# A change to a kernel

A Trainium2 kernel in raw Bass. Each change is traced through the code before it is run; then its result is given, and at the end why.

## The inputs

From the reference program:

~~~python
kernel_name = 'mk_recurrent_d1_jaxref_r8_5a8500'
~~~

The reference program's inputs, by name, type and shape:

~~~text
L0_attn_x: float32 [16, 512, 128]
L0_attn_time_maa_k: float32 [128]
L0_attn_time_maa_v: float32 [128]
L0_attn_time_maa_r: float32 [128]
L0_attn_time_decay: float32 [16]
L0_attn_time_faaaa: float32 [16]
L0_attn_Wr: float32 [128, 128]
L0_attn_br: float32 [128]
L0_attn_Wk: float32 [128, 128]
L0_attn_bk: float32 [128]
L0_attn_Wv: float32 [128, 128]
L0_attn_bv: float32 [128]
L0_attn_Wo: float32 [128, 128]
L0_attn_bo: float32 [128]
L0_ffn_gate_W: float32 [8, 128]
L0_ffn_w1_e: float32 [8, 128, 512]
L0_ffn_w3_e: float32 [8, 128, 512]
L0_ffn_w2_e: float32 [8, 512, 128]
L0_ffn_w1_s: float32 [8, 128, 64]
L0_ffn_w3_s: float32 [8, 128, 64]
L0_ffn_w2_s: float32 [8, 64, 128]
~~~

## The kernel

This version passes the check below. Parts that the changes do not touch are left out, as marked.

~~~python
from contextlib import ExitStack
import numpy as np
import concourse.bass as bass
from concourse import mybir
F32, F16, I32 = mybir.dt.float32, mybir.dt.float16, mybir.dt.int32
ALU = mybir.AluOpType
ACT = mybir.ActivationFunctionType
AX = mybir.AxisListType.X
P = 128
HEADS, HD = 16, 8
Q = 32
CH = P // Q
HPG = Q // HD
SEQ = 512
TPS = SEQ // P
EXPERTS, WIDTH = 8, 512
FC = WIDTH // P
EW = 3 * WIDTH
UNIT = 256
XS = SEQ + 2
SW = 2.0 ** 8
SA = 2.0 ** 8
SS = 2.0 ** 4
SY = 2.0 ** 6
CONST = {}
def constants(routed):
# ... lines 27 to 46 left out
    for name, a in parts.items():
        a = np.asarray(a, np.float32)
        CONST[name] = (at, a.shape[1])
        at += a.shape[1]
        out.append(a)
    return np.concatenate(out, 1)
def build(nc, nb, x, decay, per_head, maa, wT, bias, bias_rows, gateT, w1e, w3e, w2e, w1s, w3s, w2s, const, out):
    NTOK = nb * SEQ
    NT = NTOK // P
    SHARED = NTOK // UNIT
    ROUTED = 2 * NTOK // UNIT + EXPERTS - 1
    NU = SHARED + ROUTED
    NG = nb // 4
    NA = TPS * NG
    TPU = UNIT // P
    NTHR = NTOK // UNIT
    rows_in = nc.dram_tensor("sorted_rows", (ROUTED * UNIT, P), F32, kind="Internal").ap()
    rows_out = nc.dram_tensor("sorted_results", (ROUTED * UNIT, P), F32, kind="Internal").ap()
    ctx = ExitStack()
    with ctx:
        def sb(name, shape, dt=F32):
            return ctx.enter_context(nc.sbuf_tensor(name, shape, dt))
        def carve(*regions):
            left = [[r, 0] for r in regions]
            def take(shape, dt=F32):
                n = int(np.prod(shape[1:]))
                words = n if dt != F16 else n // 2
                for r in left:
                    if r[1] + words <= r[0].shape[1]:
                        v = r[0][:, r[1]:r[1] + words]
                        r[1] += words
                        break
                else:
                    raise ValueError("no room")
                if dt != F32:
                    v = v.bitcast(dt)
                names = "abc"[:len(shape) - 1]
                if len(names) > 1:
                    v = v.rearrange(f"p ({' '.join(names)}) -> p {' '.join(names)}", **dict(zip(names, shape[1:])))
                return v
            return take
        sems, waited = {}, {}
        def sem(name):
            if name not in sems:
                sems[name] = ctx.enter_context(nc.semaphore(name))
            return sems[name]
        def done(instruction, name, n=1):
            instruction.then_inc(sem(name), n)
        def wait(eng, name, n):
            key = (str(eng.engine), name)
            if n > waited.get(key, 0):
                waited[key] = n
                eng.wait_ge(sem(name), n)
        cst = sb("cst", [P, const.shape[1]])
        def C(name):
            at, n = CONST[name]
            return cst[:, at:at + n]
# ... lines 104 to 109 left out
        stage = sb("stage", [P, 2, EW])
        ffn = sb("ffn", [P, NT, P])
        before = sb("before", [P, P], F16)
        ones16 = sb("ones16", [P, P], F16)
# ... lines 114 to 121 left out
        psum = [ctx.enter_context(nc.psum_tensor(f"bank{i}", [P, 512], F32)) for i in range(8)]
        NXB = 3
# ... lines 124 to 132 left out
        NYB = 3
        ybuf = sb("ybuf", [P, NYB, TPU, P])
        take = carve(ffn[:, NT // 2:, :].rearrange("p a b -> p (a b)"))
        lg = take([P, NT, EXPERTS])
        ta = take([P, NT, EXPERTS])
# ... lines 138 to 142 left out
        zsum = sb("zsum", [P, NT])
        gates = [sb(f"gates{k}", [P, NT]) for k in range(2)]
        incl = take([P, EXPERTS, NT])
        posn = take([P, NT, EXPERTS])
# ... lines 147 to 198 left out
        NUM = 3
# ... lines 200 to 207 left out
        yl = take([P, 2, 512], F16)
        picked = [take([P, 2, 4, P]) for k in range(2)]
        xin = take([P, 2, 4, P])
        mo = take([P, 2, 4, P])
        gt = take([P, 2, 512])
        res = take([P, 2, 512])
# ... lines 214 to 216 left out
        block = ctx.enter_context(nc.Block())
        pe, act, dve, pool, sp = {}, {}, {}, {}, {}
        V, A, T, G = nc.vector, nc.scalar, nc.tensor, nc.gpsimd
        def rep(ap, n):
            return ap.unsqueeze(2).to_broadcast([ap.shape[0], ap.shape[1], n])
        def rep_mid(ap, n):
            return ap.unsqueeze(1).to_broadcast([ap.shape[0], n, ap.shape[1]])
        def sp_start():
            for b in range(nb):
                done(nc.sync.dma_start(rows[:, b * TPS:(b + 1) * TPS, :], x_rows[b]), f"x_in{b}", 16)
                if b == 0:
                    done(nc.sync.dma_start(cst[:, :], const), "const_in", 16)
                    done(nc.sync.dma_start(gate32[:, :], gateT), "gate_in", 16)
                    for dst, src in ((dec, decay), (hdc, per_head), (mx, maa), (w32, wT), (brk, bias)):
                        done(nc.sync.dma_start(dst[:], src), "small_in", 16)
        def expert_of(k):
            return (k - 1) % (EXPERTS + 1)
        def sp_weights(k):
            s, e = k % 2, expert_of(k)
            if k >= 2:
                wait(nc.sync, "w_lo", k - 1)
            w1, w3, w2 = (w1s, w3s, w2s) if e == EXPERTS else (w1e[e], w3e[e], w2e[e])
            for i, w in enumerate((w1, w3, w2)):
                dst = stage[:, s, i * WIDTH:(i + 1) * WIDTH]
                if e == EXPERTS and i < 2:
                    w = w.rearrange("n d f -> d n f")
                    dst = dst.rearrange("p (n f) -> p n f", n=8)
                elif i == 2:
                    w = (w.rearrange("n f d -> (n f) d") if e == EXPERTS else w).rearrange("(c p) d -> p c d", p=P)
                    dst = dst.rearrange("p (c d) -> p c d", d=P)
                done(nc.sync.dma_start(dst, w), f"w_in{s}", 16)
        def sp_zero():
            wait(nc.sync, "zeros", 1)
            n = ROUTED * UNIT
            z = zero_rows
            flat = rows_in.rearrange("(p a) d -> p (a d)", p=P)
            width, at = flat.shape[1], 0
            while at < width:
                k = min(z.shape[1], width - at)
                done(nc.sync.dma_start(flat[:, at:at + k], z[:, 0:k]), "zeroed", 16)
                at += k
        zero_rows = ffn[:, 0:NT // 2, :].rearrange("p a b -> p (a b)")
        zero_dmas = -(-ROUTED * UNIT // (NT // 2 * P))
        def dve_prologue():
            done(V.memset(ffn[:, 0:NT // 2, :], 0.0), "zeros")
            wait(V, "const_in", 16)
            done(V.tensor_copy(before[:, :], C("before")), "tri")
            done(V.memset(ones16[:, :], 1.0), "tri")
            wait(V, "gate_in", 16)
            done(V.tensor_scalar(gate32[:, :], gate32[:, :], SW, None, ALU.mult), "gate_s")
            wait(V, "gate_s", 1)
            done(V.tensor_copy(gateh[:, :], gate32[:, :]), "gate_s")
            wait(V, "gate_s", 2)
            done(V.tensor_tensor(gatel[:, :], gate32[:, :], gateh[:, :], ALU.subtract), "gate_s")
        def pool_prologue():
            for t in (xh, xl):
                for b in range(nb):
                    done(G.memset(t[:, b * XS:b * XS + 2], 0.0), "zero_cols")
        def dve_stats(b):
            wait(V, f"x_in{b}", 16)
            for t in range(b * TPS, (b + 1) * TPS):
                done(V.bn_stats(stats[:, t, :], rows[:, t, :]), "bn")
            wait(V, "bn", (b + 1) * TPS)
            for t in range(b * TPS, (b + 1) * TPS):
                done(V.bn_aggr(mv[:, t, :], stats[:, t, :]), "mv")
            wait(V, "mv", (b + 1) * TPS)
            done(V.tensor_scalar(vare[:, b * TPS:(b + 1) * TPS], mv[:, b * TPS:(b + 1) * TPS, 1], 1e-5, None,
                                 ALU.add), "vare")
        def act_std(b):
            wait(A, "vare", b + 1)
            done(A.activation(std[:, b * TPS:(b + 1) * TPS], vare[:, b * TPS:(b + 1) * TPS], ACT.Sqrt), "std")
        def dve_norm(b):
            wait(V, "std", b + 1)
            done(V.reciprocal(rstd[:, b * TPS:(b + 1) * TPS], std[:, b * TPS:(b + 1) * TPS]), "rstd")
            wait(V, "rstd", b + 1)
            for t in range(b * TPS, (b + 1) * TPS):
                done(V.tensor_scalar(rows[:, t, :], rows[:, t, :], mv[:, t, 0:1], rstd[:, t:t + 1],
                                     ALU.subtract, ALU.mult), "normed")
        def pe_flip(b):
            wait(T, "const_in", 16)
            wait(T, "normed", (b + 1) * TPS)
            if b >= 4:
                wait(T, "x_lo", b - 3)
            for t in range(TPS):
                i = T.transpose(psum[b % 4][:, t * P:(t + 1) * P], rows[:, b * TPS + t, :], C("ident"))
            done(i, "flipped")
        def act_flip(b):
            wait(A, "flipped", b + 1)
            done(A.copy(xh[:, b * XS + 2:(b + 1) * XS], psum[b % 4][:, :]), "x_hi")
        def dve_flip(b):
            wait(V, "x_hi", b + 1)
            done(V.tensor_tensor(xl[:, b * XS + 2:(b + 1) * XS], psum[b % 4][:, :], xh[:, b * XS + 2:(b + 1) * XS],
                                 ALU.subtract), "x_lo")
        def pe_gate(b):
            wait(T, "gate_s", 3)
            wait(T, "x_lo", b + 1)
            for t in range(TPS):
                at = b * XS + 2 + t * P
                o = psum[7][:, (b * TPS + t) * EXPERTS:(b * TPS + t + 1) * EXPERTS]
                T.matmul(o, xh[:, at:at + P], gateh[:, :], start=True, stop=False)
                T.matmul(o, xh[:, at:at + P], gatel[:, :], start=False, stop=False)
                i = T.matmul(o, xl[:, at:at + P], gateh[:, :], start=False, stop=True)
            done(i, "logits")
        def act_split_w(k):
            s, e = k % 2, expert_of(k)
            wait(A, "w_scaled", k + 1)
            done(A.copy(wh[:, e * EW:(e + 1) * EW], stage[:, s, :]), "w_hi")
        def pool_split_w(k):
            s, e = k % 2, expert_of(k)
            wait(G, f"w_in{s}", 48 * (k // 2 + 1))
            done(G.tensor_scalar(stage[:, s, :], stage[:, s, :], SW, None, ALU.mult), "w_scaled")
            wait(G, "w_scaled", k + 1)
            wait(G, "w_hi", k + 1)
            done(G.tensor_tensor(wl[:, e * EW:(e + 1) * EW], stage[:, s, :], wh[:, e * EW:(e + 1) * EW],
                                 ALU.subtract), "w_lo")
        def dve_route():
            n = [0]
            def link(i):
                n[0] += 1
                done(i, "route")
                wait(V, "route", n[0])
# ... lines 338 to 341 left out
            for k in range(2):
                link(V.tensor_reduce(top[k][:, :], cur[:, :, :], AX, ALU.max))
                link(V.tensor_tensor(ta[:, :, :], cur[:, :, :], rep(top[k][:, :], EXPERTS), ALU.is_equal))
                link(V.tensor_tensor(ta[:, :, :], ta[:, :, :], rank, ALU.mult))
                link(V.tensor_reduce(tc_[:, :], ta[:, :, :], AX, ALU.max))
                link(V.tensor_tensor(oh[k][:, :, :], rep(tc_[:, :], EXPERTS), rank, ALU.is_equal))
                if k == 0:
                    link(V.scalar_tensor_tensor(tb[:, :, :], oh[0][:, :, :], -3e38, lg[:, :, :], ALU.mult, ALU.add))
                    cur = tb
            link(V.tensor_tensor(chosen[:, :, :], oh[0][:, :, :], oh[1][:, :, :], ALU.add))
            done(V.tensor_tensor(ta[:, :, :], lg[:, :, :], rep(top[0][:, :], EXPERTS), ALU.subtract), "shifted")
            done(V.tensor_tensor(tc_[:, :], top[1][:, :], top[0][:, :], ALU.subtract), "shifted")
            wait(V, "counts", 1)
            for e in range(EXPERTS):
                i = V.tensor_tensor_scan(
                    incl[:, e, :], C("ones").to_broadcast([P, NT]),
                    psum[1][:, 0:NT * EXPERTS].rearrange("p (t e) -> p e t", e=EXPERTS)[:, e, :],
                    0.0, ALU.mult, ALU.add)
                done(i, "scanned")
            wait(V, "scanned", EXPERTS)
            link(V.tensor_tensor(over[:, :, :], rep(incl[:, :, NT - 1], NTHR),
                                 rep_mid(C("units")[:, 0:NTHR], EXPERTS), ALU.is_gt))
            link(V.tensor_reduce(room[:, :], over[:, :, :], AX, ALU.add))
            link(V.tensor_scalar(room[:, :], room[:, :], float(UNIT), None, ALU.mult))
            link(V.tensor_tensor_scan(ends[:, :], C("ones").to_broadcast([P, EXPERTS]), room[:, :], 0.0,
                                      ALU.mult, ALU.add))
            link(V.tensor_tensor(begins[:, :], ends[:, :], room[:, :], ALU.subtract))
            link(V.tensor_tensor(eun[:, :, 1:EXPERTS], rep(C("units")[:, 0:ROUTED], EXPERTS - 1),
                                 rep_mid(begins[:, 1:EXPERTS], ROUTED), ALU.is_ge))
            link(V.tensor_reduce(eidf[:, :], eun[:, :, 1:EXPERTS], AX, ALU.add))
            done(V.tensor_copy(eid[:, :], eidf[:, :]), "unit_experts")
            tot = psum[1][:, 0:NT * EXPERTS].rearrange("p (t e) -> p t e", e=EXPERTS)
            cum = psum[0][:, 0:NT * EXPERTS].rearrange("p (t e) -> p t e", e=EXPERTS)
            link(V.tensor_tensor(posn[:, :, :], incl[:, :, :].rearrange("p e t -> p t e"), tot, ALU.subtract))
            link(V.tensor_tensor(posn[:, :, :], posn[:, :, :], cum, ALU.add))
            link(V.tensor_tensor(posn[:, :, :], posn[:, :, :], rep_mid(begins[:, :], NT), ALU.add))
            for k in range(2):
                link(V.tensor_tensor(tb[:, :, :], posn[:, :, :], oh[k][:, :, :], ALU.mult))
                link(V.tensor_reduce(posf[:, :], tb[:, :, :], AX, ALU.add))
                done(V.tensor_copy(pos[k][:, :], posf[:, :]), "places")
                wait(V, "places", k + 1)
            wait(V, "exps", 2)
            link(V.tensor_reduce(zsum[:, :], ta[:, :, :], AX, ALU.add))
            link(V.reciprocal(zsum[:, :], zsum[:, :]))
            done(V.tensor_scalar(gates[0][:, :], zsum[:, :], 0.5, None, ALU.mult), "gates")
            wait(V, "gates", 1)
            done(V.tensor_tensor(gates[1][:, :], tc_[:, :], gates[0][:, :], ALU.mult), "gates")
        def act_route():
            wait(A, "shifted", 2)
            done(A.activation(ta[:, :, :], ta[:, :, :], ACT.Exp, scale=1.0 / SW), "exps")
            done(A.activation(tc_[:, :], tc_[:, :], ACT.Exp, scale=1.0 / SW), "exps")
        ROUTE_CHOSEN = 1 + 5 * 2 + 1 + 1
        def pe_route():
            wait(T, "tri", 2)
            wait(T, "route", ROUTE_CHOSEN)
            m = chosen[:, :, :].rearrange("p t e -> p (t e)")
            T.matmul(psum[0][:, 0:NT * EXPERTS], before[:, :], m, start=True, stop=True)
            done(T.matmul(psum[1][:, 0:NT * EXPERTS], ones16[:, :], m, start=True, stop=True), "counts")
        def pool_scatter():
            wait(G, "places", 2)
            wait(G, "normed", NT)
            wait(G, "zeroed", 16 * zero_dmas)
            for t in range(NT):
                for k in range(2):
                    done(G.indirect_dma_start(rows_in, bass.IndirectOffsetOnAxis(pos[k][:, t:t + 1], 0),
                                              rows[:, t, :], None), "scattered", 16)
        def routed(v):
            return v >= SHARED
        def sp_sorted(v):
            r = v - SHARED
            wait(nc.sync, "scattered", 16 * 2 * NT)
            if r >= NXB:
                wait(nc.sync, "s_flipped", r - NXB + 1)
            done(nc.sync.dma_start(srows[:, r % NXB, :, :],
                                   rows_in[r * UNIT:(r + 1) * UNIT, :].rearrange("(t p) d -> p t d", p=P)),
                 f"s_in{r % NXB}", 16)
        def pe_sorted(v):
            r = v - SHARED
            wait(T, f"s_in{r % NXB}", 16 * (r // NXB + 1))
            if r == 0:
                wait(T, "route", ROUTE_CHOSEN)
            if r >= 2:
                wait(T, "s_lo", r - 1)
            for t in range(TPU):
                i = T.transpose(psum[6 + r % 2][:, t * P:(t + 1) * P], srows[:, r % NXB, t, :], C("ident"))
            done(i, "s_flipped")
        def act_sorted(v):
            r = v - SHARED
            wait(A, "s_flipped", r + 1)
            if r >= NXB:
                wait(A, "up", 2 * (v - NXB + 1))
            done(A.copy(sxh[:, r % NXB, :], psum[6 + r % 2][:, 0:UNIT]), "s_hi")
        def dve_sorted(v):
            r = v - SHARED
            wait(V, "s_hi", r + 1)
            done(V.tensor_tensor(sxl[:, r % NXB, :], psum[6 + r % 2][:, 0:UNIT], sxh[:, r % NXB, :],
                                 ALU.subtract), "s_lo")
        expert_at = {}
        def weights(v, part, c):
            at = part * WIDTH + c * P
            if not routed(v):
                at += EXPERTS * EW
                return wh[:, at:at + P], wl[:, at:at + P]
            d = bass.ds(expert_at[v] + at, P)
            return wh[:, d], wl[:, d]
        def pe_up(v, h):
# ... lines 448 to 451 left out
            if routed(v):
                if h == 0:
                    wait(T, "w_lo", EXPERTS + 1)
                    wait(T, "unit_experts", 1)
                    expert_at[v] = T.value_load(eid[0:1, v - SHARED:v - SHARED + 1], min_val=0,
                                                max_val=EXPERTS - 1) * EW
                r = v - SHARED
                wait(T, "s_lo", r + 1)
                mh, ml = sxh[:, r % NXB, :], sxl[:, r % NXB, :]
            else:
                at = v * UNIT // SEQ * XS + 2 + v * UNIT % SEQ
                mh, ml = xh[:, at:at + UNIT], xl[:, at:at + UNIT]
# ... lines 464 to 473 left out
        def act_up(v, h):
            i = 2 * v + h
            wait(A, "up", i + 1)
            if i == 0:
                wait(A, "aconst_ready", 1)
            if i >= 2:
                wait(A, "gated", i - 1)
            done(A.activation(sg[:, i % 2, :], psum[2 * (i % 2)][:, :], ACT.Silu, scale=1.0 / SW), "silu")
        def dve_up(v, h):
            i = 2 * v + h
            wait(V, "silu", i + 1)
            if i >= 2:
                wait(V, "gu_lo", i - 1)
            done(V.tensor_tensor(gu[:, i % 2, :], sg[:, i % 2, :], psum[2 * (i % 2) + 1][:, :], ALU.mult), "gated")
        def act_split(v, h):
            i = 2 * v + h
            wait(A, "gated", i + 1)
            if v >= 2:
                wait(A, "down", v - 1)
            done(A.copy(guh[:, v % 2, h * 2 * UNIT:(h + 1) * 2 * UNIT], gu[:, i % 2, :]), "gu_hi")
        def dve_split(v, h):
            i = 2 * v + h
            wait(V, "gu_hi", i + 1)
            s = slice(h * 2 * UNIT, (h + 1) * 2 * UNIT)
            done(V.tensor_tensor(gul[:, v % 2, s], gu[:, i % 2, :], guh[:, v % 2, s], ALU.subtract), "gu_lo")
        def pe_down(v):
            wait(T, "gu_lo", 2 * v + 2)
            if v >= 2:
                wait(T, "y_out", v - 1)
            for c in range(FC):
                a, b = weights(v, 2, c)
                for t in range(TPU):
                    o = psum[4 + v % 2][:, t * P:(t + 1) * P]
                    s = slice(c * UNIT + t * P, c * UNIT + (t + 1) * P)
                    T.matmul(o, guh[:, v % 2, s], a, start=(c == 0 and t == 0), stop=False)
                    T.matmul(o, guh[:, v % 2, s], b, start=False, stop=False)
                    k = T.matmul(o, gul[:, v % 2, s], a, start=False,
                                 stop=(c == FC - 1 and t == TPU - 1))
            done(k, "down")
        def act_down(v):
            wait(A, "down", v + 1)
            src = psum[4 + v % 2][:, 0:UNIT]
            if not routed(v):
                if v == 0:
                    wait(A, "zeroed", 16 * zero_dmas)
                done(A.mul(ffn[:, v * TPU:(v + 1) * TPU, :].rearrange("p t d -> p (t d)"), src,
                           0.5 / 8 / SW / SW), "y_out")
            else:
                r = v - SHARED
                if r >= NYB:
                    wait(A, f"y_stored{r % NYB}", 16 * (r // NYB))
                done(A.mul(ybuf[:, r % NYB, :, :].rearrange("p t d -> p (t d)"), src, 1.0 / SW / SW), "y_out")
        def sp_down(v):
            r = v - SHARED
            if r >= 0:
                wait(nc.sync, "y_out", v + 1)
                done(nc.sync.dma_start(rows_out[r * UNIT:(r + 1) * UNIT, :].rearrange("(t p) d -> p t d", p=P),
                                       ybuf[:, r % NYB, :, :]), f"y_stored{r % NYB}", 16)
        def act_aconst():
            wait(A, "small_in", 80)
            done(A.activation(rate[:, :], dec[:, :], ACT.Exp), "rates")
            done(A.activation(rates[:, :], hdc[:, 0:HEADS], ACT.Exp), "rates")
            wait(A, "rates", 5)
            done(A.activation(wmat[:, :, :], wtmp[:, :, :], ACT.Exp, scale=-1.0), "decays")
            done(A.activation(wk[:, :].rearrange("p (h n) -> p h n", n=HD), rep(rates[:, :], HD), ACT.Exp,
                              scale=C("to_end")), "decays")
            done(A.activation(wb0[:, :], C("step"), ACT.Exp, scale=nrate[:, :]), "decays")
            done(A.activation(ws[:, :], rate[:, :], ACT.Exp, scale=-float(Q)), "decays")
        def dve_aconst():
            n = [0]
            def link(i):
                n[0] += 1
                done(i, "aconst")
                wait(V, "aconst", n[0])
# ... lines 548 to 552 left out
            link(V.tensor_scalar(nrate[:, :], rate[:, :], -1.0, None, ALU.mult))
            done(V.tensor_tensor(wtmp[:, :, :], rep(rates[:, :], Q), rep_mid(C("gap"), HEADS), ALU.mult), "rates")
            wait(V, "decays", 4)
            link(V.tensor_tensor(wmat[:, :, :], wmat[:, :, :], rep_mid(C("later"), HEADS), ALU.mult))
            link(V.tensor_tensor(wtmp[:, :, :], rep(hdc[:, HEADS:2 * HEADS], Q), rep_mid(C("same"), HEADS), ALU.mult))
            link(V.tensor_tensor(wmat[:, :, :], wmat[:, :, :], wtmp[:, :, :], ALU.add))
            link(V.tensor_scalar(wb[:, :], wb0[:, :], SY / SS / SW, None, ALU.mult))
            link(V.tensor_scalar(omx[:, :], mx[:, :], -1.0, 1.0, ALU.mult, ALU.add))
            for i in range(3):
                link(V.tensor_scalar(ws32[:, i, :], w32[:, i, :], omx[:, i:i + 1], SW, ALU.mult, ALU.mult))
# ... lines 563 to 573 left out
            link(V.scalar_tensor_tensor(brw[0:2, :], brl[0:2, :], C("ident")[0:2, 1:2], bro[0:2, :],
                                        ALU.mult, ALU.add))
            link(V.tensor_copy(f2[:, :], C("first2")))
            done(V.tensor_copy(f2y[:, :], C("first2y")), "aconst_ready")
        def dve_state0():
            wait(V, "down", NU)
            done(V.memset(st[:, :, :, :], 0.0), "ready")
        def sp_bias():
            for i in range(2):
                done(nc.sync.dma_start(bro[i:i + 1, :], bias_rows), "bias_in", 16)
        def where(u):
            return u // NG, u % NG
        def cols(t, g, shift):
            def of(tt):
                v = t[:, 4 * g * XS:4 * (g + 1) * XS].rearrange("p (b s) -> p b s", s=XS)
                return v[:, :, 2 + tt * P - shift:2 + (tt + 1) * P - shift]
            return of
        KV, PR, PK, PO = (0, 1), 2, 3, 4
        proj_order = []
        def prow(u, k):
            return proj_order.index((u, k))
        def pe_proj(u, k):
            tt, g = where(u)
            n = prow(u, k)
            o = psum[n % 2]
            if n >= 2:
                wait(T, "proj_free", n - 1)
            if u == 0 and k == 0:
                wait(T, "ready", 1)
                wait(T, "zero_cols", 2 * nb)
                wait(T, "aconst_ready", 1)
            if k not in KV:
                i = 0
                for shift in range(2):
                    mh, ml = cols(xh, g, shift)(tt), cols(xl, g, shift)(tt)
                    wsl = 3 * shift + k - PR
                    for a, m in ((wph, mh), (wph, ml), (wpl, mh)):
                        j = T.matmul(o[:, :], a[:, wsl, :], m, start=(i == 0), stop=(i == 5))
                        i += 1
            else:
                for s in range(2):
                    b = 2 * k + s
# ... lines 616 to 618 left out
                    for shift in range(2):
                        ch, cl = cols(xh, g, shift)(tt)[:, b, :], cols(xl, g, shift)(tt)[:, b, :]
                        for a, m in ((ch, wph), (ch, wpl), (cl, wph)):
                            j = T.matmul(oo, a, m[:, 3 * shift + 1:3 * shift + 3, :].rearrange("p a d -> p (a d)"),
# ... lines 623 to 625 left out
        def act_proj(u, k):
# ... lines 627 to 632 left out
            if k in KV:
# ... lines 634 to 636 left out
                done(A.copy(kth[:, s, 2 * k:2 * k + 2, :], kt[:, k, :, :]), "kt_hi")
            else:
                i = k - PR
                done(A.activation((rh, kh)[i][:, s, :], o[:, :], ACT.Identity, bias=brs[:, i:i + 1]), "proj_hi")
        def dve_proj1(u, k):
            n = prow(u, k)
            if k in KV:
                wait(V, "proj", n + 1)
                if u >= 1:
                    wait(V, "kt_lo", 2 * u + k - 1)
                v3 = psum[n % 2][:, :].rearrange("p (s c) -> p s c", s=2)
                done(V.tensor_tensor(kt[:, k, :, :], v3[:, :, 0:P], rep_mid(wk[:, :], 2), ALU.mult), "kdec")
        def dve_proj2(u, k):
# ... lines 650 to 652 left out
            if k in KV:
# ... lines 654 to 658 left out
                done(V.tensor_tensor(ktl[:, s, b, :], kt[:, k, :, :], kth[:, s, b, :], ALU.subtract),
                     "kt_lo")
            else:
                i = k - PR
                hi, lo = ((rh, rl), (kh, kl))[i]
                done(V.scalar_tensor_tensor(lo[:, s, :], o[:, :], brs[:, i:i + 1], hi[:, s, :],
                                            ALU.add, ALU.subtract), "proj_free")
        def act_mask(u, half):
            s = u % 2
            src, dst = ((rh, rmh), (rl, rml))[half]
            wait(A, "proj_free", prow(u, PR) + 1)
            for q in range(HPG):
                done(A.mul(dst[:, s, q, :], src[:, s, :], C("slot")[:, q:q + 1]), "rmask")
        def of_step(j):
            return j // 4, j % 4, j // 4 % NG
        def last_step(j):
            u, c, _ = of_step(j)
            return j - 1 if c else 4 * (u - NG) + 3
        def version(j):
            u, c, _ = of_step(j)
            return (4 * where(u)[0] + c) % 2
        def pe_inter(j):
            u, c, g = of_step(j)
            if c == 0 and u >= 1:
                wait(T, "yint", u)
            wait(T, "state_lo", j + 1)
            wait(T, "proj_free", prow(u, PR) + 1)
            for b in range(4):
                o = psum[7][:, b * P + c * Q:b * P + (c + 1) * Q]
                S = slice(b * P, (b + 1) * P)
                R = slice(b * P + c * Q, b * P + (c + 1) * Q)
# ... lines 690 to 693 left out
        def pe_update(j):
            u, c, g = of_step(j)
            wait(T, "kt_lo", 2 * u + 2)
            if j >= 1:
                wait(T, "um", j)
            R = slice(c * Q, (c + 1) * Q)
            for b in range(4):
                o = psum[6][:, b * P:(b + 1) * P]
                T.matmul(o, kth[R, u % 2, b, :], vh[R, u % 2, b, :], start=True, stop=False)
                T.matmul(o, kth[R, u % 2, b, :], vl[R, u % 2, b, :], start=False, stop=False)
                k = T.matmul(o, ktl[R, u % 2, b, :], vh[R, u % 2, b, :], start=False, stop=True)
            done(k, "upd")
        def dve_update(j):
            wait(V, "upd", j + 1)
            if j >= NUM:
                wait(V, "state", j - NUM + 1)
            done(V.tensor_tensor(um[:, j % NUM, :].rearrange("p (b d) -> p b d", b=4),
                                 psum[6][:, :].rearrange("p (b d) -> p b d", b=4),
                                 rep_mid(C("head"), 4), ALU.mult), "um")
        def dve_state(j):
            u, c, g = of_step(j)
            wait(V, "um", j + 1)
            if last_step(j) >= 0:
                wait(V, "state", last_step(j) + 1)
                wait(V, "state_lo", last_step(j) + 1)
            a = version(j)
            done(V.scalar_tensor_tensor(st[:, g, 1 - a, :], st[:, g, a, :], ws[:, 0:1], um[:, j % NUM, :],
                                        ALU.mult, ALU.add), "state")
        def act_state(j):
            u, c, g = of_step(j)
            if last_step(j) >= 0:
                wait(A, "state", last_step(j) + 1)
            else:
                wait(A, "ready", 1)
            if j >= 2:
                wait(A, "inter", j - 1)
            done(A.copy(sh[:, j % 2, :], st[:, g, version(j), :]), "state_hi")
        def pool_state(j):
            u, c, g = of_step(j)
            wait(G, "state_hi", j + 1)
            done(G.tensor_tensor(sl[:, j % 2, :], st[:, g, version(j), :], sh[:, j % 2, :], ALU.subtract),
                 "state_lo")
        def pe_local_av(u, b):
            i, s = 4 * u + b, u % 2
            n, (vu, vb) = i - 1, divmod(i - 1, 4)
            vs = vu % 2
            for g in range(CH):
                if u < NA:
                    if g == 0:
                        wait(T, "rmask", 8 * (u + 1))
                        wait(T, "proj_free", prow(u, PK) + 1)
                        if i >= 2:
                            wait(T, "a_dec", i - 1)
                    R = slice(g * Q, (g + 1) * Q)
                    wait(T, "local", 4 * i + g)
                    for n3, (ka, ra) in enumerate(((kh, rmh), (kh, rml), (kl, rmh))):
                        for c in range(CH):
                            X = slice(b * P + c * Q, b * P + (c + 1) * Q)
                            k = T.matmul(psum[2 + i % 2][c * Q:(c + 1) * Q, g * P:(g + 1) * P],
                                         ka[R, s, X], ra[R, s, :, X], start=(n3 == 0), stop=(n3 == 2))
                    done(k, "local")
                if n >= 0:
                    c = g
                    if c == 0:
                        wait(T, "a_lo", n + 1)
                        if n >= 2:
                            wait(T, "ysel", 3 * (n - 1))
                    R = slice(c * Q, (c + 1) * Q)
                    wait(T, "av", 4 * n + c)
                    for n3, (va, aa) in enumerate(((vh, ah), (vl, ah), (vh, al))):
                        for m in range(CH):
                            M, N = slice(m * Q, (m + 1) * Q), slice(m * P, (m + 1) * P)
                            k = T.matmul(psum[4 + n % 2][M, c * P:(c + 1) * P],
                                         va[R, vs, vb, M], aa[R, n % 2, N], start=(n3 == 0), stop=(n3 == 2))
                    done(k, "av")
        def dve_local1(u, b):
            i = 4 * u + b
            wait(V, "local", 4 * (i + 1))
            if i >= 2:
                wait(V, "a_lo", i - 1)
            done(V.tensor_tensor(a32[:, i % 2, :], psum[2 + i % 2][:, :],
                                 wmat[:, :, :].rearrange("p h i -> p (h i)"), ALU.mult), "a_dec")
        def act_local(u, b):
            i = 4 * u + b
            wait(A, "a_dec", i + 1)
            if i >= 2:
                wait(A, "av", 4 * (i - 1))
            done(A.copy(ah[:, i % 2, :], a32[:, i % 2, :]), "a_hi")
        def dve_local2(u, b):
            i = 4 * u + b
            wait(V, "a_hi", i + 1)
            done(V.tensor_tensor(al[:, i % 2, :], a32[:, i % 2, :], ah[:, i % 2, :], ALU.subtract), "a_lo")
        def act_av(u, b):
            i = 4 * u + b
            wait(A, "av", 4 * (i + 1))
            if u >= 2:
                wait(A, "y32", u - 1)
            y4 = psum[4 + i % 2][:, :].rearrange("p (c q i) -> p c q i", c=CH, q=HPG)
            done(A.mul(yacc[:, u % 2, b, :].rearrange("p (c i) -> p c i", c=CH), y4[:, :, 0, :],
                       C("slot_y")[:, 0:1]), "ysel0")
        def dve_av(u, b):
            i = 4 * u + b
            wait(V, "ysel0", i + 1)
            y4 = psum[4 + i % 2][:, :].rearrange("p (c q i) -> p c q i", c=CH, q=HPG)
            acc = yacc[:, u % 2, b, :].rearrange("p (c i) -> p c i", c=CH)
            for q in range(1, HPG):
                m = C("slot_y")[:, q:q + 1]
                if q > 1:
                    wait(V, "ysel", 3 * i + q - 1)
                done(V.scalar_tensor_tensor(acc, y4[:, :, q, :], m, acc, ALU.mult, ALU.add), "ysel")
        def dve_join1(u):
            s = u % 2
            wait(V, "inter", 4 * (u + 1))
            done(V.tensor_tensor(yint[:, s, :].rearrange("p (a i) -> p a i", i=Q),
                                 psum[7][:, :].rearrange("p (a i) -> p a i", i=Q),
                                 rep_mid(wb[:, :], 16), ALU.mult), "yint")
        def dve_join2(u):
            s = u % 2
            wait(V, "yint", u + 1)
            wait(V, "ysel", 12 * (u + 1))
            if u >= 2:
                wait(V, "y_lo", u - 1)
            done(V.tensor_tensor(y32[:, s, :], yint[:, s, :], yacc[:, s, :, :].rearrange("p b d -> p (b d)"),
                                 ALU.add), "y32")
        def act_join(u):
            s = u % 2
            wait(A, "y32", u + 1)
            if u >= 2:
                wait(A, "proj", prow(u - 2, PO) + 1)
            done(A.copy(yh[:, s, :], y32[:, s, :]), "y_hi")
        def dve_join3(u):
            s = u % 2
            wait(V, "y_hi", u + 1)
            done(V.tensor_tensor(yl[:, s, :], y32[:, s, :], yh[:, s, :], ALU.subtract), "y_lo")
        def pe_out(u):
            s, n = u % 2, prow(u, PO)
            wait(T, "y_lo", u + 1)
            wait(T, "proj_free", n - 1)
            for b in range(4):
                o = psum[n % 2][:, b * P:(b + 1) * P]
                D = slice(b * P, (b + 1) * P)
                T.matmul(o, f2y[:, :], brw[:, 2 * P:3 * P], start=True, stop=False)
                T.matmul(o, yh[:, s, D], wph[:, 6, :], start=False, stop=False)
                T.matmul(o, yh[:, s, D], wpl[:, 6, :], start=False, stop=False)
                k = T.matmul(o, yl[:, s, D], wph[:, 6, :], start=False, stop=True)
            done(k, "proj")
        def tile(u, b):
            tt, g = where(u)
            return (4 * g + b) * TPS + tt
        def sp_fetch(u):
            tt, g = where(u)
            wait(nc.sync, "down", NU)
            if u >= 2:
                wait(nc.sync, "res", u - 1)
            done(nc.sync.dma_start(xin[:, u % 2, :, :], x_unit[g, tt]), f"x_again{u % 2}", 16)
        def pool_fetch(u, b):
            if u == 0 and b == 0:
                wait(G, "down", NU)
                for i in range(NYB):
                    wait(G, f"y_stored{i}", 16 * len(range(i, ROUTED, NYB)))
            if u >= 2:
                wait(G, "moe", 8 * (u - 1))
            t = tile(u, b)
            for k in range(2):
                done(G.indirect_dma_start(picked[k][:, u % 2, b, :], None, rows_out,
                                          bass.IndirectOffsetOnAxis(pos[k][:, t:t + 1], 0)),
                     f"picked{u % 2}", 16)
        def dve_moe(u):
            s = u % 2
            wait(V, f"picked{s}", 16 * 8 * (u // 2 + 1))
            wait(V, "y_out", SHARED)
            wait(V, "gates", 2)
            if u >= 2:
                wait(V, "moe_silu", u - 1)
            for k in range(2):
                for b in range(4):
                    t = tile(u, b)
                    src = ffn[:, t, :] if k == 0 else mo[:, s, b, :]
                    done(V.scalar_tensor_tensor(mo[:, s, b, :], picked[k][:, s, b, :], gates[k][:, t:t + 1], src,
                                                ALU.mult, ALU.add), "moe")
                if k == 0:
                    wait(V, "moe", 8 * u + 4)
        def act_moe(u):
            s = u % 2
            wait(A, "moe", 8 * (u + 1))
            if u >= 2:
                wait(A, "res", u - 1)
            done(A.activation(gt[:, s, :], mo[:, s, :, :].rearrange("p b d -> p (b d)"), ACT.Silu), "moe_silu")
        def dve_end(u):
            s, n = u % 2, prow(u, PO)
            wait(V, "proj", n + 1)
            wait(V, "moe_silu", u + 1)
            if u >= 2:
                wait(V, f"stored{s}", 16 * (u // 2))
            done(V.scalar_tensor_tensor(res[:, s, :], psum[n % 2][:, :], 1.0 / SY / SW, gt[:, s, :],
                                        ALU.mult, ALU.mult), "proj_free")
            wait(V, "proj_free", n + 1)
            wait(V, f"x_again{s}", 16 * (u // 2 + 1))
            done(V.tensor_tensor(res[:, s, :], res[:, s, :], xin[:, s, :, :].rearrange("p b d -> p (b d)"),
                                 ALU.add), "res")
        def sp_end(u):
            tt, g = where(u)
            wait(nc.sync, "res", u + 1)
            done(nc.sync.dma_start(out_unit[g, tt], res[:, u % 2, :].rearrange("p (b d) -> p b d", b=4)),
                 f"stored{u % 2}", 16)
        stages = {
            "start": dict(sp=sp_start, dve=dve_prologue, pool=pool_prologue),
            "bias": dict(sp=sp_bias),
            "weights_in": dict(sp=sp_weights),
            "zero": dict(sp=sp_zero),
            "stats": dict(dve=dve_stats, act=act_std),
            "norm": dict(dve=dve_norm),
            "flip": dict(pe=pe_flip, act=act_flip),
            "flip2": dict(dve=dve_flip),
            "gate": dict(pe=pe_gate),
            "split_w": dict(act=act_split_w, pool=pool_split_w),
            "route": dict(dve=dve_route, act=act_route, pe=pe_route, pool=pool_scatter),
            "aconst": dict(act=act_aconst, dve=dve_aconst),
            "sorted_in": dict(sp=sp_sorted),
            "sorted": dict(pe=pe_sorted, act=act_sorted, dve=dve_sorted),
            "up": dict(pe=pe_up, act=act_up, dve=dve_up),
            "split": dict(act=act_split, dve=dve_split),
            "down": dict(pe=pe_down, act=act_down, sp=sp_down),
            "state0": dict(dve=dve_state0),
            "proj": dict(pe=pe_proj, act=act_proj, dve=dve_proj1),
            "proj2": dict(dve=dve_proj2),
            "mask": dict(act=act_mask),
            "inter": dict(pe=pe_inter),
            "update": dict(pe=pe_update, dve=dve_update),
            "state": dict(dve=dve_state),
            "state_parts": dict(act=act_state, pool=pool_state),
            "products": dict(pe=pe_local_av),
            "local": dict(dve=dve_local1, act=act_local),
            "local2": dict(dve=dve_local2),
            "av": dict(act=act_av, dve=dve_av),
            "join_state": dict(dve=dve_join1),
            "join": dict(dve=dve_join2, act=act_join),
            "join2": dict(dve=dve_join3),
            "out": dict(pe=pe_out),
            "x_again": dict(sp=sp_fetch),
            "fetch": dict(pool=pool_fetch),
            "moe": dict(dve=dve_moe, act=act_moe),
            "end": dict(dve=dve_end, sp=sp_end),
        }
        plan = [("start",), ("bias",), ("weights_in", 0), ("weights_in", 1), ("zero",)]
        split = 0
        for b in range(nb + 2):
            if b < nb:
                plan.append(("stats", b))
            if 1 <= b <= nb:
                plan += [("norm", b - 1), ("flip", b - 1)]
            if b >= 2:
                plan += [("flip2", b - 2), ("gate", b - 2)]
            if (b >= nb // 2 or b >= 6) and split <= EXPERTS:
                plan.append(("split_w", split))
                if split + 2 <= EXPERTS:
                    plan.append(("weights_in", split + 2))
                split += 1
        for k in range(split, EXPERTS + 1):
            plan.append(("split_w", k))
            if k + 2 <= EXPERTS:
                plan.append(("weights_in", k + 2))
        plan.append(("route",))
        plan.append(("aconst",))
        for v in range(NU + 1):
            if v < NU:
                if routed(v):
                    for w in range(v + 2, v + 3) if v > SHARED else range(v, v + 3):
                        if w < NU:
                            plan.append(("sorted_in", w))
                    for w in range(v + 1, v + 2) if v > SHARED else range(v, v + 2):
                        if w < NU:
                            plan.append(("sorted", w))
                for h in range(2):
                    plan += [("up", v, h), ("split", v, h)]
            if v > 0:
                plan.append(("down", v - 1))
        def proj(u, k):
            proj_order.append((u, k))
            return ("proj", u, k)
        plan += [("state0",), ("x_again", 0)]
        for k in range(4):
            plan += [proj(0, k), ("proj2", 0, k)]
            if k == PR:
                plan += [("mask", 0, 0), ("mask", 0, 1)]
        plan += [("state_parts", 0), ("update", 0), ("update", 1)]
        plan += [("fetch", 0, b) for b in range(4)]
        NJ = 4 * NA
        for u in range(NA + 1):
            for i in range(4):
                j = 4 * u + i
                more = u + 1 < NA
                if u < NA:
                    plan += [("inter", j), ("state", j)]
                    if i == 3:
                        plan.append(("join_state", u))
                    if j + 1 < NJ:
                        plan.append(("state_parts", j + 1))
                    if more:
                        plan.append(proj(u + 1, i))
                    if j + 2 < NJ:
                        plan.append(("update", j + 2))
                    if more and i == 0:
                        plan.append(("x_again", u + 1))
                    if more:
                        plan.append(("fetch", u + 1, i))
                if u < NA or i == 0:
                    plan.append(("products", u, i))
                if u < NA:
                    plan.append(("local", u, i))
                if more:
                    plan.append(("proj2", u + 1, i))
                    if i >= PR:
                        plan.append(("mask", u + 1, i - PR))
                last = (u, i - 1) if i else (u - 1, 3)
                if 0 <= last[0] < NA:
                    plan.append(("av", *last))
                if u < NA:
                    plan.append(("local2", u, i))
                if i == 0 and u > 0:
                    plan += [("join", u - 1), ("moe", u - 1)]
                if i == 1 and u > 0:
                    plan.append(("join2", u - 1))
                    proj_order.append((u - 1, PO))
                    plan += [("out", u - 1), ("end", u - 1)]
        def run(kind):
            for name, *args in plan:
                if kind in stages[name]:
                    stages[name][kind](*args)
        @block.sync
        def _(e):
            run("sp")
            for s in range(2):
                e.wait_ge(sem(f"stored{s}"), 16 * len(range(s, NA, 2)))
        @block.gpsimd
        def _(e):
            run("pool")
        @block.scalar
        def _(e):
            run("act")
        @block.vector
        def _(e):
            run("dve")
        @block.tensor
        def _(e):
            run("pe")
def kernel(**inputs):
    import concourse.bacc as bacc
    from concourse.bass_utils import run_bass_kernel_spmd
    a = {k[3:]: np.asarray(v) for k, v in inputs.items()}
    x = np.ascontiguousarray(a["attn_x"])
    nb = x.shape[0]
    arrays = {
        "x": x,
        "decay": np.repeat(a["attn_time_decay"], HD)[:, None],
        "per_head": np.broadcast_to(np.concatenate([a["attn_time_decay"], a["attn_time_faaaa"]]), (P, 2 * HEADS)),
        "maa": np.stack([a["attn_time_maa_r"], a["attn_time_maa_k"], a["attn_time_maa_v"]], 1),
        "wT": np.stack([a["attn_Wr"].T, a["attn_Wk"].T, a["attn_Wv"].T, a["attn_Wo"].T], 1),
        "bias": np.stack([a["attn_br"], a["attn_bk"]], 1),
        "bias_rows": np.concatenate([a["attn_bk"], a["attn_bv"], a["attn_bo"]])[None, :],
        "gateT": a["ffn_gate_W"].T,
        "w1e": a["ffn_w1_e"], "w3e": a["ffn_w3_e"], "w2e": a["ffn_w2_e"],
        "w1s": a["ffn_w1_s"], "w3s": a["ffn_w3_s"], "w2s": a["ffn_w2_s"],
        "const": constants(2 * nb * SEQ // UNIT + EXPERTS - 1),
    }
    arrays = {k: np.ascontiguousarray(v) for k, v in arrays.items()}
    nc = bacc.Bacc("TRN2", target_bir_lowering=False, num_devices=1)
    aps = {k: nc.dram_tensor(k, v.shape, mybir.dt.from_np(v.dtype), kind="ExternalInput").ap()
           for k, v in arrays.items()}
    out = nc.dram_tensor("out", x.shape, F32, kind="ExternalOutput").ap()
    build(nc, nb, *[aps[k] for k in arrays], out)
    return run_bass_kernel_spmd(nc, [arrays], core_ids=[0]).results[0]["out"]
~~~

## The check

Each version is built for the chip and then run in the instruction-level simulator with its race detector on. The run must end, and the outputs must be finite and agree with the reference within bounds. A version can fail by a data race, a semaphore race, a deadlock, NaN or inf, wrong values, a read of memory that it has not written, or a refusal by the build. The simulator fills memory that was never written with NaN and refuses most reads of bytes that still belong to an earlier tile.

## Change 1, to the kernel above

~~~diff
--- before.py
+++ after.py
@@ -852,30 +852,32 @@
                 for i in range(NYB):
                     wait(G, f"y_stored{i}", 16 * len(range(i, ROUTED, NYB)))
             if u >= 2:
-                wait(G, "moe", 8 * (u - 1))
+                wait(G, "moe", 4 * (u - 1))
             t = tile(u, b)
             for k in range(2):
                 done(G.indirect_dma_start(picked[k][:, u % 2, b, :], None, rows_out,
                                           bass.IndirectOffsetOnAxis(pos[k][:, t:t + 1], 0)),
                      f"picked{u % 2}", 16)
-        def dve_moe(u):
+        def pool_moe(u):
             s = u % 2
-            wait(V, f"picked{s}", 16 * 8 * (u // 2 + 1))
-            wait(V, "y_out", SHARED)
-            wait(V, "gates", 2)
-            if u >= 2:
-                wait(V, "moe_silu", u - 1)
+            tt, g = where(u)
+            wait(G, f"picked{s}", 16 * 8 * (u // 2 + 1))
+            wait(G, "y_out", SHARED)
+            wait(G, "gates", 2)
+            of = lambda a: a[:, 4 * g * TPS:4 * (g + 1) * TPS]
+            share = of(ffn).rearrange("p (b t) d -> p b t d", t=TPS)[:, :, tt, :]
             for k in range(2):
-                for b in range(4):
-                    t = tile(u, b)
-                    src = ffn[:, t, :] if k == 0 else mo[:, s, b, :]
-                    done(V.scalar_tensor_tensor(mo[:, s, b, :], picked[k][:, s, b, :], gates[k][:, t:t + 1], src,
-                                                ALU.mult, ALU.add), "moe")
-                if k == 0:
-                    wait(V, "moe", 8 * u + 4)
+                gate = of(gates[k]).rearrange("p (b t) -> p b t", t=TPS)[:, :, tt]
+                if k == 1 and u >= 2:
+                    wait(G, "moe_silu", u - 1)
+                done(G.tensor_tensor(picked[k][:, s, :, :], picked[k][:, s, :, :], rep(gate, P), ALU.mult), "moe")
+            wait(G, "moe", 4 * u + 1)
+            done(G.tensor_tensor(mo[:, s, :, :], picked[0][:, s, :, :], share, ALU.add), "moe")
+            wait(G, "moe", 4 * u + 3)
+            done(G.tensor_tensor(mo[:, s, :, :], mo[:, s, :, :], picked[1][:, s, :, :], ALU.add), "moe")
         def act_moe(u):
             s = u % 2
-            wait(A, "moe", 8 * (u + 1))
+            wait(A, "moe", 4 * (u + 1))
             if u >= 2:
                 wait(A, "res", u - 1)
             done(A.activation(gt[:, s, :], mo[:, s, :, :].rearrange("p b d -> p (b d)"), ACT.Silu), "moe_silu")
@@ -932,7 +934,7 @@
             "out": dict(pe=pe_out),
             "x_again": dict(sp=sp_fetch),
             "fetch": dict(pool=pool_fetch),
-            "moe": dict(dve=dve_moe, act=act_moe),
+            "moe": dict(pool=pool_moe, act=act_moe),
             "end": dict(dve=dve_end, sp=sp_end),
         }
         plan = [("start",), ("bias",), ("weights_in", 0), ("weights_in", 1), ("zero",)]
@@ -977,7 +979,6 @@
             if k == PR:
                 plan += [("mask", 0, 0), ("mask", 0, 1)]
         plan += [("state_parts", 0), ("update", 0), ("update", 1)]
-        plan += [("fetch", 0, b) for b in range(4)]
         NJ = 4 * NA
         for u in range(NA + 1):
             for i in range(4):
@@ -995,8 +996,10 @@
                         plan.append(("update", j + 2))
                     if more and i == 0:
                         plan.append(("x_again", u + 1))
-                    if more:
-                        plan.append(("fetch", u + 1, i))
+                    plan.append(("fetch", u, i))
+                if i == 2 and u > 0:
+                    proj_order.append((u - 1, PO))
+                    plan += [("out", u - 1), ("end", u - 1)]
                 if u < NA or i == 0:
                     plan.append(("products", u, i))
                 if u < NA:
@@ -1011,11 +1014,9 @@
                 if u < NA:
                     plan.append(("local2", u, i))
                 if i == 0 and u > 0:
-                    plan += [("join", u - 1), ("moe", u - 1)]
+                    plan.append(("join", u - 1))
                 if i == 1 and u > 0:
-                    plan.append(("join2", u - 1))
-                    proj_order.append((u - 1, PO))
-                    plan += [("out", u - 1), ("end", u - 1)]
+                    plan += [("join2", u - 1), ("moe", u - 1)]
         def run(kind):
             for name, *args in plan:
                 if kind in stages[name]:
~~~

### Trace

1. The hunks, in order.
 - `pool_fetch`: the wait on `moe` becomes `4 * (u - 1)`. It touches `picked[k]` slot u%2 and semaphores `moe` and `picked0/1`.
 - `dve_moe` becomes `pool_moe`: four Pool `tensor_tensor` instructions per unit over `picked`, `gates`, `ffn` and `mo`. `moe` rises by 4 per unit instead of 8.
 - `act_moe`: the wait on `moe` becomes `4 * (u + 1)`.
 - The stage table moves `moe` from dve to pool.
 - The plan drops the four `fetch` entries for unit 0 before the loop. `fetch` of (u, i) is now planned in trip (u, i).
 - `out` and `end` of u-1, with the append of (u-1, PO) to `proj_order`, move from the end of i == 1 to i == 2, ahead of `products`. They touch banks n % 2, `proj`, `proj_free`, `res`.
 - `moe` of u-1 moves from i == 0 to i == 1, after `join2`.

2. Counts on `moe`. `pool_moe(0)` makes increments 1 and 2 from the two multiplies, 3 from the first add and 4 from the last. The waits are 1 before the first add and 3 before the second. For u = 2 they are 9 and 11, with increments 9 to 12. The wait for 3 covers both multiplies and the first add, so `picked[1]` is complete too. Pool instructions on the eight cores may drift, but each core's later instruction reads only its own partitions, and the waits stand between dependent instructions anyway. `act_moe(0)` waits 4. The counts agree.

3. Does the new Pool work use legal operands? `picked`, `gates`, `ffn` and `mo` are all SBUF tensors or carved from SBUF regions; nothing there is PSUM, which the Trainium skill bars GpSimd from. Shapes: `picked[k][:, s, :, :]` is [128, 4, 128]. `of(gates[k])` takes 16 columns per g, viewed [128, 4, 4], and `[:, :, tt]` gives [128, 4], which `rep(gate, P)` broadcasts to [128, 4, 128]. `share` takes 16 tiles of `ffn`, viewed b by t, at tt: tile (4g+b)*4+tt, equal to `tile(u, b)`. The indices match the old ones.

4. Is `picked` overwritten too early? At trip u, `fetch(u, 0)` writes slot u%2 after waiting `moe` 4(u-1), which says units 0 to u-2 are finished. The last reader of that slot is `pool_moe(u-2)`. For u = 2 that is 4, made by `pool_moe(0)` in trip (1, 1), before `fetch(2, 0)` on the same queue. It closes with that wait. For `mo`, slot s at u = 2 was last read by `act_moe(0)`; the wait on `moe_silu` 1 is placed before the second multiply, ahead of both writes of `mo`. That also closes.

5. The first fetch now sits in trip (0, 0). It keeps `wait(G, "down", NU)` and the `y_stored` waits. `pool_moe(0)` in trip (1, 1) needs 128 on `picked0`, from eight DMAs of 16 in trips (0, 0) to (0, 3). Those are earlier on Pool's queue, so no cycle appears there.

6. Now the moved `out`/`end`. The numbering in `proj_order` must be formed first. Before the loop: (0,0) to (0,3) take 0 to 3. In u = 0, `proj(1, i)` takes 4 to 7. NA is `TPS * NG` with TPS = 4 and NG at least 1, so NA is at least 4 and `more` holds at u = 1. In u = 1: i = 0 gives (2,0) = 8, i = 1 gives (2,1) = 9. In trip i = 2, `plan.append(proj(u + 1, i))` comes first and gives (2,2) = 10; then the new lines append (0, PO) = 11. Then (2,3) = 12.

7. Can `pe_out(0)` run? n = 11. It waits `proj_free` n-1 = 10 and `y_lo` 1. Bank 11 % 2 = 1 was last used by n = 9. Does every drain of 0 to 9 precede? `proj2(2, 1)` is planned in trip (1, 1), ahead of trip (1, 2), so 10 increments can arrive. `join2` of unit 0 is planned in trip (1, 1). PE therefore can issue it and raise `proj`. The drain of n = 10 is not demanded here.

8. Then `dve_end(0)` on VectorE. It waits `proj` 12 and `moe_silu` 1, which step 5's chain can supply. It issues the `scalar_tensor_tensor` that increments `proj_free`, then
 `wait(V, "proj_free", n + 1)`, which is 12. Which increments exist by then? One per earlier projection 0 to 9, plus its own, is 11. The twelfth must be that of n = 10, unit (2, PR).

9. Who increments for n = 10? For a k outside KV, `dve_proj2` prints
 `done(V.scalar_tensor_tensor(lo[:, s, :], o[:, :], brs[:, i:i + 1], hi[:, s, :], ALU.add, ALU.subtract), "proj_free")`, with k = PR = 2. That is a VectorE instruction, in stage `proj2`. Where does the plan put `proj2(2, 2)`? In trip (1, 2) the order is: inter, state, state_parts, proj, update, fetch, `out`/`end`, products, local, then `plan.append(("proj2", u + 1, i))`. So on VectorE `proj2(2, 2)` stands after `dve_end(0)`.

10. Could another engine supply the missing one? The KV increments lie in left-out lines of `dve_proj2`, but the protocol bounds them. `pe_proj` waits `proj_free` n-1 before reusing a bank, which means one per projection. In the old plan (0, PO) was n = 10, following `proj2(2, 1)`, and `n + 1` = 11 was exactly ten earlier drains plus its own. The same one-per-projection count applies now. (2,3) = 12 cannot stand in: its `pe_proj` is planned in trip (1, 3) and waits `proj_free` 11, which is reached, so PE may get to it only if its other work allows; its `proj2` is on VectorE, behind the stuck wait. K = 3 is PK, so its increment is the same printed VectorE line.

11. Could the wait be skipped by `waited`? `wait` drops a value already waited for on that engine. A value of 12 or more would have had to be waited for on VectorE earlier, at a point where at most 10 increments exist; that would stall sooner. So it is emitted.

12. Does this occur before anything else goes wrong? The preceding trips only move fetches later and shift `moe` to Pool. `act_moe` in trip (1, 1) waits `moe` 4, fed by Pool, and Pool's other work there, `pool_state(j)`, waits `state_hi`, which ACT issues in the same plan order. `res` for u = 0 is written by no other unit before the stall. `join` keeps its place. `ffn` lower and upper halves are read on Pool under `y_out` SHARED, and `gates` under 2, so writers are ordered before the new reader. No race or uninitialised read is found ahead of the stall.

13. Weighing. The VectorE queue stops at `dve_end(0)` because the increment it needs comes from an instruction later on that same queue. This holds on every schedule, since `more` is true at u = 1. The other changes close. The forecast is a hang in trip (1, 2), with `proj_free` at 11 and a wait for 12.

Verdict before the run: it deadlocks (chance of passing: 3 in 100).

### Result

The version failed with a data race.

~~~text
PsumBankConflict: PSUM bank conflict (core 0): PE WRITE(bank0) and the earlier Activation READ(bank0) both use PSUM bank 0, partitions 0-31, and nothing orders them: the earlier instruction is Activation instruction #689 and engine PE is only synchronized with Activation instructions through #688.
Prior Instruction I-3009 : ACT Activation wait:S[proj]>=11 out=[dt.float16@wwords_set:[[27648, 128], [1, 512]]] in=[dt.float32@bank0_set:[[512, 128], [1, 512]], dt.float32@brs_set:[[2, 128], [1, 1]], 1, 0] func=ActivationFunctionType.Identity  update:S[proj_hi]++1
Current Instruction I-24861 :  PE Matmult wait:S[proj_free]>=11 out=[dt.float32@bank0_set:[[512, 128], [1, 512]]] in=[dt.float16@xh_set+4114:[[8224, 128], [514, 4], [1, 128]], dt.float16@wph_set+128:[[896, 128], [1, 128]]] start_tensor_calc=True stop_tensor_calc=False tile_size=(128, 128) tile_position=(0, 0) 
~~~

## Trying a fix

Step 9 places the fault: `dve_end(0)` stands before `proj2(2, 2)`. The message shows what PE does with that. ACT #689, waiting `proj` 11 and reading column 0 of `brs`, is `act_proj(2, 2)`, n = 10. The matmul, waiting `proj_free` 11 and reading `xh` at 4114 = 8 * 514 + 2 with slot 1 of `wph`, is `pe_proj(2, 3)`, n = 12, also bank 0. Drains 0 to 9 and that of (0, PO) = 11 already make 11, so the wait passes while n = 10 is undrained. The lines under `if i == 2 and u > 0:` set this off. Drains must follow `proj_order`; `act_mask` and `pe_inter` count on it too. Placing `out`/`end` at the end of trip i == 2 keeps their deferral and the numbers.

~~~diff
--- before.py
+++ after.py
@@ -998,7 +998,4 @@
                         plan.append(("x_again", u + 1))
                     plan.append(("fetch", u, i))
-                if i == 2 and u > 0:
-                    proj_order.append((u - 1, PO))
-                    plan += [("out", u - 1), ("end", u - 1)]
                 if u < NA or i == 0:
                     plan.append(("products", u, i))
@@ -1018,4 +1015,7 @@
                 if i == 1 and u > 0:
                     plan += [("join2", u - 1), ("moe", u - 1)]
+                if i == 2 and u > 0:
+                    proj_order.append((u - 1, PO))
+                    plan += [("out", u - 1), ("end", u - 1)]
         def run(kind):
             for name, *args in plan:
~~~

VectorE now drains n = 10 in `proj2(2, 2)` before `dve_end(0)`, so `proj_free` 11 covers it and the wait for 12 is met by eleven earlier drains and its own. `pe_proj(2, 3)` stays n = 12 and is planned afterwards. `pe_out(0)` needs only `y_lo` 1 and ten drains, both from trip (1, 1). The risk left is a second fault in the Pool work or behind left-out lines; the counts on `moe`, `moe_silu`, `res` and `stored` close. Chance of passing: 86 in 100.

The patched version passed the check.

The pass confirms that moving `out` and `end` behind `proj2` and `mask` removes the conflict and leaves no hang; the patched version was not run on a chip. It cures the fault. It gives up `out` ahead of `products`: on PE it now follows them. `moe` on Pool and the deferral stay. The ten drains before n = 10 rest partly on left-out `KV` lines. By the printed plan, leaving `out` ahead of `products` and moving only `end` behind `proj2` would give the same order of drains.

## Why change 1 failed

The rule comes from the code: `proj_free` is one counter, and `wait(T, "proj_free", n - 1)` guards bank n % 2 only if drains happen in `proj_order` order. In the kernel before the change, `out` and `end` closed trip i == 1, after `proj2` of every lower number.

A chip would be harmed (not run). `dve_end(0)` waits for 12 while the twelfth increment stands behind it on VectorE. The Trainium skill's PSUM page adds that a TensorE write overlapping a ScalarE read of one bank and quadrant raises an error and can spoil the read.

The trace in hindsight. Step 10 held the fault and passed over it. It said (2,3) = 12 "waits `proj_free` 11, which is reached, so PE may get to it", yet asked only whether that unit could supply the twelfth increment. It did not ask what the wait of 11 was meant to prove: that the bank's previous user had been drained.

Step 12 then claimed no race "ahead of the stall". It treated VectorE's stop as the end of the run, though PE continues into trip (1, 3) and touches bank 0 before any hang can be declared. Step 13's ranking fell with it.

The inverted order of `end` and `proj2`, and the wait for 12 with only 11 available, were counted correctly. That hang was not reached in the failing run.

To carry over. When a plan change moves a drain that feeds a shared counter, check for each bank-reuse wait which instruction supplies the increment that meets it, and follow the other engines past a stalled queue before ranking a hang first.
